# A change to a kernel

A Trainium2 kernel in Tile for eight cores. Each change is traced through the code before it is run; then its result is given, and at the end why.

## The inputs

From the reference program:

~~~python
kernel_name = 'mk_xattn_ffn_d1_seqx_r4_246e97'
~~~

The reference program's inputs, by name, type and shape, before any split over the cores:

~~~text
x: bfloat16 [2, 1024, 256]
ctx_1024: bfloat16 [2, 77, 256]
L0_xattn_Wq: bfloat16 [256, 256]
L0_xattn_bq: bfloat16 [256]
L0_xattn_Wk: bfloat16 [256, 256]
L0_xattn_bk: bfloat16 [256]
L0_ffn_Wr: bfloat16 [256, 8]
L0_ffn_W1: bfloat16 [8, 256, 1024]
L0_ffn_b1: bfloat16 [8, 1024]
L0_ffn_W2: bfloat16 [8, 1024, 256]
L0_ffn_b2: bfloat16 [8, 256]
~~~

## The kernel

This version passes the check below.

~~~python
from concourse import mybir
import concourse.bass as bass
from concourse.libnrt import PhysicalAddress, logical_to_physical_core_id
from concourse.replica_groups import get_dma_mask_from_physical
BF = mybir.dt.bfloat16
F32 = mybir.dt.float32
I16 = mybir.dt.int16
I32 = mybir.dt.int32
U32 = mybir.dt.uint32
PE_, ACT_, DVE_ = mybir.EngineType.PE, mybir.EngineType.Activation, mybir.EngineType.DVE
ALU = mybir.AluOpType
ACTF = mybir.ActivationFunctionType
AX = mybir.AxisListType
NC8 = ("core_a", "core_b", "hbm")
L = 77
C = 96
E = 8
def input_shard_spec():
    return {"x": (None, NC8, None)}
def kernel(tc, ins, outs):
    nc = tc.nc
    x, ctx = ins["x"], ins["ctx_1024"]
    Wq, bq, Wk, bk = (ins["L0_xattn_" + n] for n in ("Wq", "bq", "Wk", "bk"))
    Wr, W1, b1, W2, b2 = (ins["L0_ffn_" + n] for n in ("Wr", "W1", "b1", "W2", "b2"))
    out = outs[0]
    V, S, G, T = nc.vector, nc.scalar, nc.gpsimd, nc.tensor
    groups = [list(range(8))]
    with (
        tc.sbuf_pool(name="sb", bufs=1) as sb,
        tc.psum_pool(name="psy", bufs=1) as psy,
        tc.psum_pool(name="ps", bufs=6) as ps,
    ):
        cnt = [0]
        def sbt(shape, dt, name):
            return sb.tile(shape, dt, name=name)
        def pst(shape, dt=F32):
            cnt[0] += 1
            return ps.tile(shape, dt, tag="ps", name=f"ps{cnt[0]}")
        def scopy(o, i):
            S.activation(o, i, ACTF.Copy)
        ms = tc.manual_schedule()
        ms.__enter__()
        xt = sbt([128, 2, 256], BF, "xt")
        ct = sbt([L, 2, 256], BF, "ct")
        wq = sbt([128, 2, 256], BF, "wq")
        wk = sbt([128, 2, 256], BF, "wk")
        wr = sbt([128, 2, 8], BF, "wr")
        rqk = sbt([4, 128], BF, "rqk")
        rb1 = sbt([64, 128], BF, "rb1")
        b2r = sbt([8, 256], BF, "b2r")
        w1 = sbt([128, E, 2, 1024], BF, "w1")
        w2 = sbt([128, E, 8, 256], BF, "w2")
        nc.sync.dma_start(out=xt[:], in_=x.rearrange("b t d -> t b d"))
        nc.scalar.dma_start(out=wk[:], in_=Wk.rearrange("(k p) d -> p k d", p=128))
        nc.sync.dma_start(out=wq[:], in_=Wq.rearrange("(k p) d -> p k d", p=128))
        nc.scalar.dma_start(out=ct[:], in_=ctx.rearrange("b t d -> t b d"))
        nc.sync.dma_start(out=rqk[0:2, :], in_=bq.rearrange("(k p) -> k p", p=128))
        nc.scalar.dma_start(out=rqk[2:4, :], in_=bk.rearrange("(k p) -> k p", p=128))
        for e in range(E):
            nc.sync.dma_start(out=w1[:, e], in_=W1[e].rearrange("(k p) f -> p k f", p=128))
            nc.sync.dma_start(out=w2[:, e], in_=W2[e].rearrange("(k p) d -> p k d", p=128))
            if e == 1:
                nc.sync.dma_start(out=b2r[:], in_=b2[:, :])
        pid = nc.sync.partition_id()
        ident = sbt([128, 128], BF, "ident")
        ones = sbt([128, 128], BF, "ones")
        zeros = sbt([128, 128], BF, "zeros")
        pw = sbt([128, 2], F32, "pw")
        mean_w = sbt([128, 128], BF, "mean_w")
        eights = sbt([128, 128], BF, "eights")
        w8f = sbt([128, 8], F32, "w8f")
        w8r = sbt([1, 8], BF, "w8r")
        upper8 = sbt([128, 128], BF, "upper8")
        slot = sbt([128, E, C], I16, "slot")
        wrc = sbt([128, 2, 8], F32, "wrc")
        wrh = sbt([128, 2, 2, 9], BF, "wrh")
        V.memset(ones[:], 1.0)
        V.memset(zeros[:], 0.0)
        V.memset(pw[:], -0.5)
        V.memset(mean_w[:], 1.0 / 256)
        V.memset(eights[:], 8.0)
        V.memset(wrh[:, 0, :, 8:9], -1.0 / 256)
        V.memset(wrh[:, 1, :, 8:9], 0.0)
        G.affine_select(out=ident[:], in_=ones[:], compare_op=ALU.is_equal, fill=0.0,
                        base=0, pattern=[[-1, 128]], channel_multiplier=1)
        nc.gpsimd.dma_start(out=wr[:], in_=Wr.rearrange("(k p) e -> p k e", p=128))
        nc.gpsimd.dma_start(out=rb1[:], in_=b1.rearrange("e (k p) -> (e k) p", p=128))
        G.iota(w8f[:], pattern=[[-1, 8]], base=8, channel_multiplier=0,
               allow_small_or_imprecise_dtypes=True)
        G.tensor_copy(w8r[:], w8f[0:1, :])
        G.affine_select(out=upper8[:], in_=eights[:], compare_op=ALU.is_gt, fill=0.0,
                        base=0, pattern=[[1, 128]], channel_multiplier=-1)
        def warm(n):
            pw_ = pst([128, 64])
            for _ in range(n):
                T.matmul(pw_[:], ones[:], ones[:, 0:64], start=True, stop=True)
        fall = [sbt([128, 8, 256], BF, f"fall{b}") for b in range(2)]
        st = sbt([128, 2, 6], F32, "st")
        mv = sbt([128, 2, 2], F32, "mv")
        ve = sbt([128, 2], F32, "ve")
        r1 = sbt([128, 2], F32, "r1")
        xn = sbt([128, 2, 256], BF, "xn")
        xT = sbt([128, 2, 2, 128], BF, "xT")
        A = sbt([128, 2, 256], BF, "A")
        ctxT = sbt([128, 2, 2, L], BF, "ctxT")
        bqk = sbt([128, 4], BF, "bqk")
        b1c = sbt([128, 64], BF, "b1c")
        uv = sbt([128, 4], F32, "uv")
        vb = sbt([128, 2, 128], BF, "vb")
        M = sbt([128, 2, 2, L], BF, "M")
        xnT = sbt([128, 2, 2, 128], BF, "xnT")
        warm(36)
        for b in range(2):
            V.bn_stats(st[:, b], xt[:, b])
        for b in range(2):
            V.bn_aggr(mv[:, b], st[:, b])
        V.tensor_scalar(ve[:], mv[:, :, 1], 1e-5, None, ALU.add)
        G.tensor_tensor(r1[:], ve[:], pw[:], ALU.pow)
        px = pst([128, 2, 2, 128], BF)
        for b in range(2):
            for k in range(2):
                T.transpose(px[:, b, k, :], xt[:, b, k * 128:(k + 1) * 128], ident[:])
        scopy(xT[:], px[:])
        warm(10)
        pas = [None, None]
        for m in (1, 0):
            pas[m] = pst([128, 256])
            for k in range(2):
                T.matmul(pas[m][:], wk[:, k, m * 128:(m + 1) * 128], wq[:, k, :], start=(k == 0), stop=(k == 1))
        V.tensor_scalar(A[:, 1, :], pas[1][:], 1.0 / 32, None, ALU.mult)
        S.activation(A[:, 0, :], pas[0][:], ACTF.Copy, scale=1.0 / 32)
        pr = pst([128, 4], BF)
        T.transpose(pr[:], rqk[:], ident[:4, :4])
        pc = pst([128, 2, 2, L + 1], BF)
        for k in range(2):
            for b in range(2):
                T.transpose(pc[:, k, b, 0:L], ct[:, b, k * 128:(k + 1) * 128], ident[:L, :L])
        scopy(ctxT[:], pc[:, :, :, 0:L])
        pwr = pst([128, 8])
        for k in range(2):
            T.matmul(pwr[:], mean_w[:], wr[:, k, :], start=(k == 0), stop=(k == 1))
        V.tensor_copy(bqk[:], pr[:])
        puv = pst([128, 4])
        for m in range(2):
            for k in range(2):
                T.matmul(puv[:, m:m + 1], wk[:, k, m * 128:(m + 1) * 128], bqk[:, k:k + 1], start=(k == 0), stop=(k == 1))
        for m in range(2):
            for k in range(2):
                T.matmul(puv[:, 2 + m:3 + m], wq[:, k, m * 128:(m + 1) * 128], bqk[:, 2 + k:3 + k], start=(k == 0), stop=(k == 1))
        G.tensor_scalar(xn[:, 1], xt[:, 1], mv[:, 1, 0:1], r1[:, 1:2], ALU.subtract, ALU.mult)
        V.tensor_scalar(xn[:, 0], xt[:, 0], mv[:, 0, 0:1], r1[:, 0:1], ALU.subtract, ALU.mult)
        V.tensor_scalar(uv[:], puv[:], 1.0 / 32, None, ALU.mult)
        V.tensor_tensor(wrc[:], wr[:], pwr[:].unsqueeze(1).to_broadcast([128, 2, 8]), ALU.subtract)
        V.tensor_copy(wrh[:, 0, :, 0:8], wrc[:])
        V.tensor_tensor(wrh[:, 1, :, 0:8], wrc[:], wrh[:, 0, :, 0:8], ALU.subtract)
        G.tensor_copy(vb[:], uv[:, 0:2].unsqueeze(2).to_broadcast([128, 2, 128]))
        warm(4)
        pxn = pst([128, 2, 2, 128], BF)
        for k in range(2):
            T.transpose(pxn[:, 0, k, :], xn[:, 0, k * 128:(k + 1) * 128], ident[:])
        pm = pst([128, 2, 2, L])
        for m in range(2):
            for k in range(2):
                T.matmul(pm[:, m, :, :], A[:, k, m * 128:(m + 1) * 128], ctxT[:, k, :, :], start=(k == 0), stop=(k == 1))
        for k in range(2):
            T.transpose(pxn[:, 1, k, :], xn[:, 1, k * 128:(k + 1) * 128], ident[:])
        S.activation(M[:, 0], pm[:, 0], ACTF.Identity, bias=uv[:, 2:3])
        S.activation(M[:, 1], pm[:, 1], ACTF.Identity, bias=uv[:, 3:4])
        V.tensor_copy(xnT[:], pxn[:])
        G.iota(slot[:], pattern=[[-1, E], [8, C]], base=8, channel_multiplier=0)
        g = sbt([L, 2, 2, 9], BF, "g")
        pg = pst([L, 2, 9])
        for b in range(2):
            for i in range(4):
                k, h_ = i // 2, i % 2
                T.matmul(pg[:, b, :], ctxT[:, k, b, :], wrh[:, h_, k, :], start=(i == 0), stop=(i == 3))
        warm(6)
        psc = pst([128, 2, L])
        for b in range(2):
            for k in range(2):
                T.matmul(psc[:, b], xnT[:, b, k, :], M[:, k, b, :], start=(k == 0), stop=False)
            for k in range(2):
                T.matmul(psc[:, b], vb[:, k, :], ctxT[:, k, b, :], start=False, stop=(k == 1))
        nmx = sbt([128, 2], F32, "nmx")
        Pe = sbt([128, 2, L], F32, "Pe")
        P = sbt([128, 2, L], BF, "P")
        sm = sbt([128, 2], F32, "sm")
        rs = sbt([128, 2], F32, "rs")
        PT = sbt([L, 2, 128], BF, "PT")
        V.tensor_copy(g[:, 0], pg[:])
        V.tensor_reduce(nmx[:], psc[:], AX.X, ALU.max, negate=True)
        V.tensor_tensor(g[:, 1], pg[:], g[:, 0], ALU.subtract)
        for b in range(2):
            S.activation(Pe[:, b], psc[:, b], ACTF.Exp, bias=nmx[:, b:b + 1], accum_out=sm[:, b:b + 1])
        pys = [psy.tile([128, 256], F32, name=f"py{b}") for b in range(2)]
        for b in range(2):
            T.matmul(pys[b][:], ident[:], xt[:, b], start=True, stop=False, skip_group_check=True)
        plg = pst([128, 2, 9])
        T.matmul(plg[:], zeros[:], ones[:, 0:18], start=True, stop=False, skip_group_check=True)
        for b in range(2):
            for i in range(4):
                k, h_ = i // 2, i % 2
                T.matmul(plg[:, b], xT[:, b, k, :], wrh[:, h_, k, :], start=False, stop=False, skip_group_check=True)
        warm(18)
        V.reciprocal(rs[:], sm[:])
        V.tensor_tensor(P[:], Pe[:], rs[:].unsqueeze(2).to_broadcast([128, 2, L]), ALU.mult)
        ppt = pst([L, 2, 128], BF)
        for b in range(2):
            T.transpose(ppt[:, b], P[:, b], ident[:])
        V.tensor_copy(PT[:], ppt[:])
        warm(6)
        for b in range(2):
            for h_ in range(2):
                T.matmul(plg[:, b], PT[:, b], g[:, h_, b, :], start=False, stop=(h_ == 1), skip_group_check=True)
        for b in range(2):
            T.matmul(pys[b][:], PT[:, b], ct[:, b, :], start=False, stop=False, skip_group_check=True)
        warm(20)
        lm = sbt([128, 2], F32, "lm")
        ew = sbt([128, 2, 8], F32, "ew")
        code = sbt([128, 2], F32, "code")
        oh = sbt([128, 2, 8], BF, "oh")
        ohr = sbt([128, 2, 8], F32, "ohr")
        pos = sbt([128, 2], F32, "pos")
        nmu = sbt([128, 2], F32, "nmu")
        mu = sbt([128, 2], F32, "mu")
        nmr = sbt([128, 1], F32, "nmr")
        lg = sbt([128, 2, 8], F32, "lg")
        sq = sbt([128, 256], F32, "sq")
        ssq = sbt([128, 2], F32, "ssq")
        ve2 = sbt([128, 2], F32, "ve2")
        r2 = sbt([128, 2], F32, "r2")
        h = sbt([128, 2, 256], BF, "h")
        nb2 = sbt([128, 2], F32, "nb2")
        el = sbt([128, 2, 8], F32, "el")
        pe = sbt([128, 2], F32, "pe")
        pmx = sbt([128, 2], F32, "pmx")
        ohg = sbt([128, 2, 8], BF, "ohg")
        Sm = sbt([128, 2, E, C], BF, "Sm")
        Sg = sbt([128, 2, E, C], BF, "Sg")
        V.tensor_copy(nmu[:], plg[:, :, 8])
        V.tensor_reduce(lm[:], plg[:, :, 0:8], AX.X, ALU.max)
        for b in range(2):
            S.activation(sq[:], pys[b][:], ACTF.Square, bias=nmu[:, b:b + 1], accum_out=ssq[:, b:b + 1])
        for b in range(2):
            V.scalar_tensor_tensor(ew[:, b], plg[:, b, 0:8], lm[:, b:b + 1], w8f[:], ALU.is_equal, ALU.mult)
        V.tensor_reduce(code[:], ew[:], AX.X, ALU.max)
        V.tensor_tensor(oh[:], w8f[:].unsqueeze(1).to_broadcast([128, 2, 8]),
                        code[:].unsqueeze(2).to_broadcast([128, 2, 8]), ALU.is_equal)
        V.tensor_scalar(mu[:], nmu[:], -1.0, None, ALU.mult)
        V.tensor_copy(lg[:], plg[:, :, 0:8])
        V.tensor_scalar(ve2[:], ssq[:], 1.0 / 256, 1e-5, ALU.mult, ALU.add)
        G.tensor_tensor(r2[:], ve2[:], pw[:], ALU.pow)
        prk = pst([128, 2, 8])
        T.matmul(prk[:], zeros[:], ones[:, 0:16], start=True, stop=False, skip_group_check=True)
        for b in range(2):
            T.matmul(prk[:, b], ones[0:1, :], w8r[:], start=False, stop=False, skip_group_check=True)
        T.matmul(prk[:, 1], eights[:], oh[:, 0], start=False, stop=False, skip_group_check=True)
        for b in range(2):
            T.matmul(prk[:, b], upper8[:], oh[:, b], start=False, stop=True, skip_group_check=True)
        warm(16)
        prb = pst([128, 64], BF)
        T.transpose(prb[:], rb1[:], ident[:64, :64])
        pcnt = pst([128, 8])
        for b in range(2):
            T.matmul(pcnt[:], ones[:], oh[:, b], start=(b == 0), stop=(b == 1))
        warm(24)
        for b in range(2):
            V.tensor_tensor_reduce(ohr[:, b], oh[:, b], prk[:, b], 1.0, 0.0, ALU.mult, ALU.add, pos[:, b:b + 1])
        for b in range(2):
            V.tensor_scalar(Sm[:, b], slot[:], pos[:, b:b + 1], None, ALU.is_equal)
        V.tensor_tensor(nmr[:], nmu[:, 1:2], r2[:, 1:2], ALU.mult)
        S.activation(h[:, 1], pys[1][:], ACTF.Identity, bias=nmr[:], scale=r2[:, 1:2])
        V.tensor_scalar(h[:, 0], pys[0][:], mu[:, 0:1], r2[:, 0:1], ALU.subtract, ALU.mult)
        V.scalar_tensor_tensor(nb2[:], lm[:], -1.0, r2[:], ALU.mult, ALU.mult)
        for b in range(2):
            S.activation(el[:, b], lg[:, b], ACTF.Exp, bias=nb2[:, b:b + 1], scale=r2[:, b:b + 1],
                         accum_out=pe[:, b:b + 1])
        V.tensor_copy(b1c[:], prb[:])
        hs = sbt([128, 2, E, C], BF, "hs")
        pds = {}
        for hf in range(2):
            for k in range(2):
                pd = pst([128, 4, C])
                pds[hf, k] = pd
                for b in range(2):
                    T.matmul(pd[:], h[:, b, k * 128:(k + 1) * 128], Sm[:, b, hf * 4:hf * 4 + 4, :],
                             start=(b == 0), stop=(b == 1))
        for k in range(2):
            V.tensor_copy(hs[:, k, 0:4, :], pds[0, k][:])
        STs = sbt([C, E, 2, 128], BF, "STs")
        ohT = sbt([8, 2, 128], BF, "ohT")
        def build_st(j):
            pt_ = pst([C, 2, 2, 128], BF)
            for i in range(2):
                for b in range(2):
                    T.transpose(pt_[:, i, b, :], Sg[:, b, 2 * j + i, :], ident[:])
            V.tensor_copy(STs[:, 2 * j:2 * j + 2], pt_[:])
        def b2_prep():
            po_ = pst([8, 2, 128], BF)
            for b in range(2):
                T.transpose(po_[:, b, :], ohg[:, b], ident[:])
            V.tensor_copy(ohT[:], po_[:])
        def b2_term():
            for b in range(2):
                T.matmul(pys[b][:], ohT[:, b, :], b2r[:], start=False, stop=False, skip_group_check=True)
        gls = {}
        osb = {}
        def mm1(e):
            gl = sb.tile([128, 8, C], BF, tag="gl", bufs=3, name=f"gl{e}")
            gls[e] = gl
            for hf in range(2):
                p1 = pst([128, 4, C])
                for j in range(4):
                    ft = hf * 4 + j
                    for k in range(2):
                        T.matmul(p1[:, j], w1[:, e, k, ft * 128:(ft + 1) * 128], hs[:, k, e, :],
                                 start=(k == 0), stop=(k == 1))
                z = sb.tile([128, 4, C], BF, tag="z", bufs=4, name=f"z{e}{hf}")
                V.tensor_tensor(z[:], p1[:], b1c[:, e * 8 + hf * 4:e * 8 + hf * 4 + 4].unsqueeze(2).to_broadcast([128, 4, C]), ALU.add)
                S.activation(gl[:, hf * 4:hf * 4 + 4], z[:], ACTF.Gelu)
        def mm2(e):
            p2 = pst([C, 256])
            for ft in range(8):
                T.matmul(p2[:], gls[e][:, ft], w2[:, e, ft, :], start=(ft == 0), stop=(ft == 7))
            o = sb.tile([C, 256], BF, tag="o", bufs=4, name=f"o{e}")
            osb[e] = o
            scopy(o[:], p2[:])
        def comb(e):
            for b in range(2):
                T.matmul(pys[b][:], STs[:, e, b, :], osb[e][:], start=False, stop=(e == E - 1),
                         skip_group_check=True)
        key = sbt([128, 8], F32, "key")
        m8 = sbt([128, 8], F32, "m8")
        i8 = sbt([128, 8], U32, "i8")
        ef = sbt([128, 2], F32, "ef")
        kB = sbt([128, 1], F32, "kB")
        sel = sbt([128, 1], F32, "sel")
        dif = sbt([128, 1], F32, "dif")
        ovd = sbt([128, 2], F32, "ovd")
        ovi = sbt([128, 2], I32, "ovi")
        ovn = sbt([128, 2], I32, "ovn")
        mm1(0)
        V.scalar_tensor_tensor(key[:], pcnt[:], 8.0, w8f[:], ALU.mult, ALU.add)
        V.reciprocal(pmx[:], pe[:])
        for k in range(2):
            V.tensor_copy(hs[:, k, 4:8, :], pds[1, k][:])
        mm1(1)
        for b in range(2):
            V.tensor_scalar(ohg[:, b], oh[:, b], pmx[:, b:b + 1], None, ALU.mult)
            V.tensor_scalar(Sg[:, b], slot[:], pos[:, b:b + 1], pmx[:, b:b + 1], ALU.is_equal, ALU.mult)
        V.max(m8[:], key[:])
        V.max_index(i8[:], m8[:], key[:])
        V.tensor_copy(ef[:], i8[:, 0:2])
        V.tensor_scalar(kB[:], m8[:, 0:1], float(8 * C), None, ALU.subtract)
        V.tensor_tensor(sel[:], kB[:], m8[:, 1:2], ALU.is_gt)
        V.tensor_scalar(ovd[:], ef[:], float(8 * C), None, ALU.subtract)
        V.scalar_tensor_tensor(dif[:], ovd[:, 0:1], float(8 * C), ovd[:, 1:2], ALU.subtract, ALU.subtract)
        V.scalar_tensor_tensor(ovd[:, 1:2], dif[:], sel[:, 0:1], ovd[:, 1:2], ALU.mult, ALU.add)
        V.tensor_tensor(dif[:], ef[:, 0:1], ef[:, 1:2], ALU.subtract)
        V.tensor_copy(ovi[:, 0:1], i8[:, 0:1])
        V.scalar_tensor_tensor(ovi[:, 1:2], dif[:], sel[:, 0:1], ef[:, 1:2], ALU.mult, ALU.add)
        V.tensor_copy(ovn[:, 0:1], m8[:, 0:1])
        V.tensor_tensor(ovn[:, 1:2], kB[:], m8[:, 1:2], ALU.max)
        mm2(0)
        mm1(2)
        mm2(1)
        build_st(0)
        mm1(3)
        b2_prep()
        mm2(2)
        comb(0)
        for e in range(3, E):
            if e + 1 < E:
                mm1(e + 1)
            if e < 6:
                build_st(e - 2)
            if e == 5:
                b2_term()
            mm2(e)
            comb(e - 2)
        comb(E - 2)
        comb(E - 1)
        def overflow(w):
            e = nc.values_load(ovi[0:1, w:w + 1], engines=[PE_, DVE_], min_val=0, max_val=E - 1,
                               skip_runtime_bounds_check_because="an index from max_index over 8 experts")
            pw_ = sb.tile([128, 2], F32, name=f"ov_pos{w}")
            V.tensor_scalar(pw_[:], pos[:], ovd[:, w:w + 1], None, ALU.add)
            s2 = sb.tile([128, 2, C], BF, name=f"ov_s{w}")
            g2 = sb.tile([128, 2, C], BF, name=f"ov_g{w}")
            for b in range(2):
                V.tensor_scalar(s2[:, b], slot[:, 0], pw_[:, b:b + 1], None, ALU.is_equal)
                V.tensor_scalar(g2[:, b], slot[:, 0], pw_[:, b:b + 1], pmx[:, b:b + 1], ALU.is_equal, ALU.mult)
            b1e = sb.tile([128, 8], BF, name=f"ov_b{w}")
            V.tensor_copy(b1e[:], b1c[:].rearrange("p (e f) -> p e f", e=E)[:, bass.ds(e, 1), :].rearrange("p o f -> p (o f)"))
            pd = pst([128, 2, C])
            for k in range(2):
                for b in range(2):
                    T.matmul(pd[:, k], h[:, b, k * 128:(k + 1) * 128], s2[:, b], start=(b == 0), stop=(b == 1))
            hs2 = sb.tile([128, 2, C], BF, name=f"ov_h{w}")
            V.tensor_copy(hs2[:], pd[:])
            pt_ = pst([C, 2, 128], BF)
            for b in range(2):
                T.transpose(pt_[:, b, :], g2[:, b], ident[:])
            st2 = sb.tile([C, 2, 128], BF, name=f"ov_st{w}")
            V.tensor_copy(st2[:], pt_[:])
            gl2 = sb.tile([128, 8, C], BF, name=f"ov_gl{w}")
            z2 = sb.tile([128, 8, C], BF, name=f"ov_z{w}")
            for hf in range(2):
                p1 = pst([128, 4, C])
                for j in range(4):
                    ft = hf * 4 + j
                    for k in range(2):
                        T.matmul(p1[:, j], w1[:, bass.ds(e, 1), k, ft * 128:(ft + 1) * 128].rearrange("p o f -> p (o f)"),
                                 hs2[:, k], start=(k == 0), stop=(k == 1))
                V.tensor_tensor(z2[:, hf * 4:hf * 4 + 4], p1[:],
                                b1e[:, hf * 4:hf * 4 + 4].unsqueeze(2).to_broadcast([128, 4, C]), ALU.add)
                S.activation(gl2[:, hf * 4:hf * 4 + 4], z2[:, hf * 4:hf * 4 + 4], ACTF.Gelu)
            p2 = pst([C, 256])
            for ft in range(8):
                T.matmul(p2[:], gl2[:, ft], w2[:, bass.ds(e, 1), ft, :].rearrange("p o f -> p (o f)"),
                         start=(ft == 0), stop=(ft == 7))
            o2 = sb.tile([C, 256], BF, name=f"ov_o{w}")
            V.tensor_copy(o2[:], p2[:])
            for b in range(2):
                T.matmul(pys[b][:], st2[:, b, :], o2[:], start=False, stop=True, skip_group_check=True)
        why = "a token count"
        n0 = nc.values_load(ovn[0:1, 0:1], engines=[PE_, ACT_, DVE_], min_val=0, max_val=4095,
                            skip_runtime_bounds_check_because=why)
        with tc.If(n0 > 8 * C + 8):
            overflow(0)
            n1 = nc.values_load(ovn[0:1, 1:2], engines=[PE_, ACT_, DVE_], min_val=0, max_val=4095,
                                skip_runtime_bounds_check_because=why)
            with tc.If(n1 > 8 * C + 8):
                overflow(1)
        fins = [sbt([128, 256], BF, f"fin{b}") for b in range(2)]
        V.tensor_copy(fins[0][:], pys[0][:])
        scopy(fins[1][:], pys[1][:])
        ms.__exit__(None, None, None)
        pieces = [(b, slice(q * 64, q * 64 + 64)) for b in range(2) for q in range(2)]
        with tc.collective(replica_groups=groups, shared_outs=[f[:] for f in fall], sems=4) as cc:
            for arm in tc.SwitchCoreId([mybir.EngineType.Pool], n=128):
                rank = arm.logical % 8
                phys = [logical_to_physical_core_id(arm.logical - rank + r, arm.node_id_4) for r in range(8)]
                root = PhysicalAddress.from_phys(phys[0], node_id=arm.pa.node_id)
                for i, (b, q) in enumerate(pieces):
                    cc.remote_dma(
                        fall[b][q, rank], fins[b][q, :], remote_sem=cc.sems[i], pid=root.pnc, routing_id=root.rid,
                        dma_engine_mask=get_dma_mask_from_physical(arm.pa.phys, root.phys))
                if rank == 0:
                    total = sum(get_dma_mask_from_physical(p, root.phys).bit_count() for p in phys)
                    for i, (b, q) in enumerate(pieces):
                        cc.wait_inc(cc.sems[i], total, acquire=[fall[b][q]])
        with tc.If(pid == 0):
            for b, q in pieces:
                nc.sync.dma_start(out=out[b].rearrange("(r t) d -> t r d", t=128)[q], in_=fall[b][q])
~~~

## The check

Each version is built for the chip and then run in the instruction-level simulator with its race detector on. The run must end, and the outputs must be finite and agree with the reference within bounds. A version can fail by a data race, a semaphore race, a deadlock, NaN or inf, wrong values, a read of memory that it has not written, or a refusal by the build. The simulator fills memory that was never written with NaN and refuses most reads of bytes that still belong to an earlier tile. Tile gives a tile its slot at its first write; tiles of one tag take their slots in the order in which the code first writes them, while other ready work may be reordered; a deadlock over slots is found when the kernel is built.

## Change 1, to the kernel above

~~~diff
--- before.py
+++ after.py
@@ -276,6 +276,34 @@
             S.activation(el[:, b], lg[:, b], ACTF.Exp, bias=nb2[:, b:b + 1], scale=r2[:, b:b + 1],
                          accum_out=pe[:, b:b + 1])
         V.tensor_copy(b1c[:], prb[:])
+        key = sbt([128, 8], F32, "key")
+        m8 = sbt([128, 8], F32, "m8")
+        i8 = sbt([128, 8], U32, "i8")
+        ef = sbt([128, 2], F32, "ef")
+        kB = sbt([128, 1], F32, "kB")
+        sel = sbt([128, 1], F32, "sel")
+        dif = sbt([128, 1], F32, "dif")
+        d2 = sbt([128, 1], F32, "d2")
+        mB = sbt([128, 1], F32, "mB")
+        ovd = sbt([128, 2], F32, "ovd")
+        ovi = sbt([128, 2], I32, "ovi")
+        ovn = sbt([128, 2], I32, "ovn")
+        V.scalar_tensor_tensor(key[:], pcnt[:], 8.0, w8f[:], ALU.mult, ALU.add)
+        V.max(m8[:], key[:])
+        V.max_index(i8[:], m8[:], key[:])
+        G.tensor_copy(ef[:], i8[:, 0:2])
+        V.tensor_scalar(kB[:], m8[:, 0:1], float(8 * C), None, ALU.subtract)
+        V.tensor_tensor(sel[:], kB[:], m8[:, 1:2], ALU.is_gt)
+        V.tensor_tensor(mB[:], kB[:], m8[:, 1:2], ALU.max)
+        G.tensor_scalar(ovd[:], ef[:], float(8 * C), None, ALU.subtract)
+        G.tensor_tensor(dif[:], ef[:, 0:1], ef[:, 1:2], ALU.subtract)
+        G.tensor_scalar(d2[:], dif[:], float(8 * C), sel[:, 0:1], ALU.subtract, ALU.mult)
+        G.tensor_scalar(dif[:], dif[:], sel[:, 0:1], None, ALU.mult)
+        G.tensor_tensor(ovd[:, 1:2], ovd[:, 1:2], d2[:], ALU.add)
+        G.tensor_tensor(ef[:, 1:2], ef[:, 1:2], dif[:], ALU.add)
+        G.tensor_copy(ovi[:], ef[:])
+        G.tensor_copy(ovn[:, 0:1], m8[:, 0:1])
+        G.tensor_copy(ovn[:, 1:2], mB[:])
         hs = sbt([128, 2, E, C], BF, "hs")
         pds = {}
         for hf in range(2):
@@ -329,18 +357,7 @@
             for b in range(2):
                 T.matmul(pys[b][:], STs[:, e, b, :], osb[e][:], start=False, stop=(e == E - 1),
                          skip_group_check=True)
-        key = sbt([128, 8], F32, "key")
-        m8 = sbt([128, 8], F32, "m8")
-        i8 = sbt([128, 8], U32, "i8")
-        ef = sbt([128, 2], F32, "ef")
-        kB = sbt([128, 1], F32, "kB")
-        sel = sbt([128, 1], F32, "sel")
-        dif = sbt([128, 1], F32, "dif")
-        ovd = sbt([128, 2], F32, "ovd")
-        ovi = sbt([128, 2], I32, "ovi")
-        ovn = sbt([128, 2], I32, "ovn")
         mm1(0)
-        V.scalar_tensor_tensor(key[:], pcnt[:], 8.0, w8f[:], ALU.mult, ALU.add)
         V.reciprocal(pmx[:], pe[:])
         for k in range(2):
             V.tensor_copy(hs[:, k, 4:8, :], pds[1, k][:])
@@ -348,19 +365,6 @@
         for b in range(2):
             V.tensor_scalar(ohg[:, b], oh[:, b], pmx[:, b:b + 1], None, ALU.mult)
             V.tensor_scalar(Sg[:, b], slot[:], pos[:, b:b + 1], pmx[:, b:b + 1], ALU.is_equal, ALU.mult)
-        V.max(m8[:], key[:])
-        V.max_index(i8[:], m8[:], key[:])
-        V.tensor_copy(ef[:], i8[:, 0:2])
-        V.tensor_scalar(kB[:], m8[:, 0:1], float(8 * C), None, ALU.subtract)
-        V.tensor_tensor(sel[:], kB[:], m8[:, 1:2], ALU.is_gt)
-        V.tensor_scalar(ovd[:], ef[:], float(8 * C), None, ALU.subtract)
-        V.scalar_tensor_tensor(dif[:], ovd[:, 0:1], float(8 * C), ovd[:, 1:2], ALU.subtract, ALU.subtract)
-        V.scalar_tensor_tensor(ovd[:, 1:2], dif[:], sel[:, 0:1], ovd[:, 1:2], ALU.mult, ALU.add)
-        V.tensor_tensor(dif[:], ef[:, 0:1], ef[:, 1:2], ALU.subtract)
-        V.tensor_copy(ovi[:, 0:1], i8[:, 0:1])
-        V.scalar_tensor_tensor(ovi[:, 1:2], dif[:], sel[:, 0:1], ef[:, 1:2], ALU.mult, ALU.add)
-        V.tensor_copy(ovn[:, 0:1], m8[:, 0:1])
-        V.tensor_tensor(ovn[:, 1:2], kB[:], m8[:, 1:2], ALU.max)
         mm2(0)
         mm1(2)
         mm2(1)
@@ -376,10 +380,14 @@
                 build_st(e - 2)
             if e == 5:
                 b2_term()
-            mm2(e)
+            if e + 1 < E:
+                mm2(e)
             comb(e - 2)
-        comb(E - 2)
-        comb(E - 1)
+        p2 = pst([C, 256])
+        for ft in range(8):
+            T.matmul(p2[:], gls[E - 1][:, ft], w2[:, E - 1, ft, :], start=(ft == 0), stop=(ft == 7))
+            if ft == 3:
+                comb(E - 2)
         def overflow(w):
             e = nc.values_load(ovi[0:1, w:w + 1], engines=[PE_, DVE_], min_val=0, max_val=E - 1,
                                skip_runtime_bounds_check_because="an index from max_index over 8 experts")
@@ -432,6 +440,9 @@
                                 skip_runtime_bounds_check_because=why)
             with tc.If(n1 > 8 * C + 8):
                 overflow(1)
+        osb[E - 1] = sbt([C, 256], BF, "o_last")
+        scopy(osb[E - 1][:], p2[:])
+        comb(E - 1)
         fins = [sbt([128, 256], BF, f"fin{b}") for b in range(2)]
         V.tensor_copy(fins[0][:], pys[0][:])
         scopy(fins[1][:], pys[1][:])
~~~

### Trace

1. The hunks, in order.
- Hunk 1: the overflow block (`key` to `ovn`) moves up to just after `V.tensor_copy(b1c[:], prb[:])`. Two [128, 1] F32 tiles, `d2` and `mB`, are new. Most of the small arithmetic moves from `V` to `G`. It reads PSUM tile `pcnt`.
- Hunk 2: the old tile declarations and the old `key` instruction, which stood after `mm1(0)`, go.
- Hunk 3: the old thirteen-instruction remainder, after the `Sg` loop, goes.
- Hunk 4: the loop skips `mm2(7)`. An open-coded `p2` of tag "ps" is accumulated with `comb(6)` inside it, and the final `comb(7)` leaves this place.
- Hunk 5: after the `If`, `o_last` is declared, `scopy` reads `p2`, and `comb(7)` runs.

2. Is every new name written before it is read? `key` takes `pcnt` and `w8f`; both are written earlier, by the two `T.matmul(pcnt[:], ...)` and by `G.iota(w8f[:]...)`. `m8`, `i8`, `ef`, `kB`, `sel` and `mB` follow in dependency order. `dif` is written by the `G.tensor_tensor` before `d2` reads it. `ovd` is written whole before its column 1 is updated. All of `ovi` comes from `ef`, and the two columns of `ovn` come from `m8` and `mB`. No unwritten byte is read.

3. Does the arithmetic agree with the old? Here 8*C = 768. Old `ovd` = ef − 768, and the old first `dif` = (ef0 − 768) − 768 − (ef1 − 768) = ef0 − ef1 − 768. New `d2` = (ef0 − ef1 − 768)·sel, added to `ovd[:, 1:2]`: the same value. With ef0 = 5, ef1 = 2, sel = 1: d2 = −765, ovd1 = −766 − 765 = −1531. The old form gives −766 + (−763 − 768 + 766) = −1531. With sel = 0 both give −766.

Old `ovi[:, 1:2]` = (ef0 − ef1)·sel + ef1. New: `dif` is multiplied by sel in place after `d2` has read it, then added to `ef[:, 1:2]`; 2 + 3 = 5 in both. `ovd` is computed from `ef` before `ef` is altered. `ovi[:, 0:1]` is ef0 and `ovn` is (m0, max(m0 − 768, m1)), as before. Equal.

4. Are the operands legal on GpSimd? The Trainium skill's PSUM page says GpSimd cannot access PSUM. The only PSUM operand of the block is `pcnt`, and `V.scalar_tensor_tensor(key[:], pcnt[:], ...)` reads it on the vector engine, with `w8f` in SBUF as the other tensor, so one PSUM input. Every `G` operand is a tile from `sb`.

The conversions U32 to F32 and F32 to I32 are of small integers, exact in fp32. `sel[:, 0:1]` is an F32 [128, 1] scalar, the kind that `G.tensor_scalar(xn[:, 1], ...)` also takes; pairing it with an immediate is two scalar operands in the same instruction form.

5. Can the GpSimd chain read stale data? Consecutive Pool instructions are not a barrier between Q7 cores, by the GPSIMD page, and that bites where a core reads partitions that another core wrote. Here each instruction works on all 128 partitions from partition 0, lane for lane, so core k rereads its own sixteen. The in-place updates of `dif`, `ovd` and `ef` have identical input and output addresses. The crossings from `V` to `G` (`i8`, `sel`, `m8`, `mB`) and from `G` to the register loads (`ovi`, `ovn`) are tile dependencies, and Tile issues the semaphores for them. None is inside a critical section.

6. Does the earlier `key` close a cycle? `V` waits there for `pcnt`, written before `warm(24)` on the tensor queue. Those matmuls need `oh`, which `V` wrote long before. The matmuls of `pds` need `h` and `Sm`, both issued before the moved block. No wait points forward. `pcnt` also falls free sooner.

7. The new `p2` occupies one of six "ps" slots from its first matmul until `scopy(osb[E - 1][:], p2[:])`, which comes after the `If`. Is there a slot deadlock in the overflow code? `overflow(w)` writes `pd`, `pt_`, two `p1` and a local `p2`: five tiles per call, ten for both.

Under strict rotation, the sixth of them would need the slot of the outer `p2`, whose reader is after the block. The base code tells against strict rotation: from `prk` as slot 0, the sequence is warm 1, `prb` 2, `pcnt` 3, warm 4, four `pd` at 5, 0, 1, 2, and then the first `p1` of `mm1(0)` would land on 3. There `pcnt` was still awaiting the `key` read that stood on `V` behind `mm1(0)`'s own additions, a cycle that the build would have refused. So a slot is taken from those that are free.

With five free slots, `overflow(0)` fits even with nothing released. In `overflow(1)` every predecessor has its reader earlier in program order: `hs2` reads `pd`, `st2` reads `pt_`, the additions read `p1`, `o2` reads `p2`. No cycle remains.

8. Is each expert combined once? `comb(0)` runs before the loop. Trip e = 3: `mm1(4)`, `build_st(1)`, `mm2(3)`, `comb(1)`. Trip e = 5: `mm1(6)`, `build_st(3)`, `b2_term`, `mm2(5)`, `comb(3)`. Trip e = 6: `mm1(7)`, `mm2(6)`, `comb(4)`. Trip e = 7: no `mm2`, `comb(5)`. Then `comb(6)` after ft = 3, with `osb[6]` set by `mm2(6)`. Then `comb(7)` after the `If`, with `osb[7]` set on the line above. `STs` rows 6 and 7 come from `build_st(3)`. All eight, once each.

9. Does `comb(6)` inside the `p2` group spoil it? By the Trainium skill's PSUM page, a `first_mm` matmul clears bits over the bank holding its output. `comb(6)` writes the `pys` banks with start=False, and `p2` has its own bank. On the overflow path the `pys` matmul has `stop=True` and `comb(7)` adds afterwards; the same page says that `last_mm` has no observable effect. `skip_group_check=True` stands on both. Addition order changes only fp32 rounding.

10. Does anything depend on whether the `If` is taken? `p2`, `gls[7]` and `STs` are written before it and `o_last` after it, on the common path. The name `p2` inside `overflow` is local to that function. `fins` still follow `comb(7)`, which writes `pys`. SBUF growth is 576 bytes per partition, and eight PSUM banks are used as before.

11. Weighing. The riskiest new access is the late read of `p2` across a block that draws on the same tag. It is closed by the five other slots, freed by in-order readers such as `V.tensor_copy(hs2[:], pd[:])`. The remaining doubts are the accounting of a slot held across an `If` and the mixed immediate and pointer scalars on GpSimd; no printed line turns either into a fault. The forecast is a pass.

Verdict before the run: it passes the check (chance of passing: 83 in 100).

### Result

The version deadlocked.

~~~text
concourse.bass_interp.DeadlockException: Deadlock detected!
Tile ps59_907 (needed by I-892, BassTileConditionalBlock from kernel.py::437) is waiting for a slot of tag 'ps' of pool 'ps' (bufs=6); only 1 of that tag's slots is held (by ps58_876), but this control-flow block can't start until as many are free as its body uses.
If the tiles on a line above must be live at the same time, raise bufs= for their tag or give some of them another tag.
Core 0, ins I-1026, InstActivation from kernel.py::40 deadlocked waiting for instruction I-892, BassTileConditionalBlock from kernel.py::437 to start in instruction I-1026
Core 0, ins I-1027, InstMatmult from kernel.py::358 deadlocked waiting for instruction I-1026, InstActivation from kernel.py::40 to complete in instruction I-1027
Core 0, ins I-1027, InstMatmult from kernel.py::358 deadlocked waiting for instruction I-954, InstMatmult from kernel.py::433 to start in instruction I-1027
Core 0, ins I-1027, InstMatmult from kernel.py::358 deadlocked waiting for instruction I-892, BassTileConditionalBlock from kernel.py::437 to start in instruction I-1027
Core 0, ins I-1027, InstMatmult from kernel.py::358 deadlocked waiting for instruction I-1023, InstMatmult from kernel.py::433 to start in instruction I-1027
Core 0, ins I-1028, InstMatmult from kernel.py::358 deadlocked waiting for instruction I-1026, InstActivation from kernel.py::40 to complete in instruction I-1028
Core 0, ins I-1028, InstMatmult from kernel.py::358 deadlocked waiting for instruction I-1027, InstMatmult from kernel.py::358 to start in instruction I-1028
Core 0, ins I-1031, InstTensorCopy from kernel.py::447 deadlocked waiting for instruction I-10
~~~

## Trying a fix

The message says that block I-892, `with tc.If(n0 > 8 * C + 8)` at line 437, cannot start: it needs a slot for `ps59`, while `ps58` holds one. Counted through `pst`, `ps58` is the outer `p2` and `ps59` is `pd` of `overflow(0)`. The body writes ten "ps" tiles, so it likely asks for all six slots at once; step 7 let it start on five. The only reader that frees `p2` is `scopy` (I-1026), which the change put after the `If`, and which waits for I-892. That closes the cycle. The two `comb(7)` matmuls and the `fins` copy queue behind it; the message is cut in that last line. A repair must read `p2` out before the block. The six `ps` and two `py` tiles fill eight banks, so no seventh slot is available. `comb(E - 1)` can stay late, as it reads only SBUF.

~~~diff
--- before.py
+++ after.py
@@ -389,4 +389,6 @@
             if ft == 3:
                 comb(E - 2)
+        osb[E - 1] = sbt([C, 256], BF, "o_last")
+        scopy(osb[E - 1][:], p2[:])
         def overflow(w):
             e = nc.values_load(ovi[0:1, w:w + 1], engines=[PE_, DVE_], min_val=0, max_val=E - 1,
@@ -441,6 +443,4 @@
             with tc.If(n1 > 8 * C + 8):
                 overflow(1)
-        osb[E - 1] = sbt([C, 256], BF, "o_last")
-        scopy(osb[E - 1][:], p2[:])
         comb(E - 1)
         fins = [sbt([128, 256], BF, f"fin{b}") for b in range(2)]
~~~

The copy into `o_last` now waits only for the eight `p2` matmuls, so all six "ps" slots can fall free before the `If`. Across the block only `pys`, in its own pool, and SBUF tiles stay live. No tile or bank is added. `comb(E - 1)` after the block adds to the same sums as before. What remains is a fault that the deadlock hid, such as in the GpSimd chain with its mixed scalars; the trace's arithmetic there holds, so a pass is likely. Chance of passing: 88 in 100.

The patched version passed the check.

The pass confirms that the `If` starts once `p2` is read out; the patched version was not run on a chip. It cures the fault, keeps the early overflow block and the late `comb(7)`, and gives up the copy behind the `If`. "A repair must read `p2` out before the block" is too strong: by the message's rule, both `overflow` calls could instead share five PSUM tiles, which leaves one slot for `p2`.

## Why change 1 failed

The rule comes from the message: for a tag whose tiles in the body are all made there, as `ps` here, a control-flow block starts only when as many slots of the tag are free as its body uses, wherever the readers stand inside the body. The kernel before the change has the same body and passes, so six free slots suffice. What protected it was `mm2(7)`, whose own `scopy` read its `p2` ahead of the block, so none was held.

On a chip. The build stops while the instructions are being ordered, so no program exists and nothing reaches a chip.

The trace in hindsight. Step 7 went wrong. It asked the right question and counted "ten for both" correctly, then closed with "With five free slots, `overflow(0)` fits even with nothing released" and freed slots by in-order readers inside `overflow(1)`. That treated the body as straight-line code. It assumed, without checking, that a block may start with part of its slots and recycle the rest as it goes.

The printed lines showed that one `tc.If(n0 > 8 * C + 8)` encloses both calls and that their ten tiles outnumber the six slots, so that the body can use all six. Ten against `bufs=6` is no fault alone, since the kernel before the change has the same body; the rule that a block starts only with all its slots free is printed only in the message. Step 7's argument against strict rotation concerns code outside any block.

Step 10 saw that `p2` is "written before it and `o_last` after it" and judged only the data, not the held slot. Step 11 then rested its pass on step 7, though it named the right access as the riskiest and listed the slot held across the `If` among its doubts. Its other doubt, the mixed scalars on GpSimd, is cleared for the check by the patched version, which keeps them and passes.

To carry over. When a change keeps a pool tile live across a conditional block that draws on the same tag, add the held tiles to the slots the whole block claims at its start, and compare the sum with `bufs`. A body that makes more tiles than `bufs`, like the ten here, may claim every slot, and readers inside the block do not let it start with fewer.
